# A change to a kernel

A Trainium2 kernel in Tile for eight cores. Each change is traced through the code before it is run; then its result is given, and at the end why.

## The inputs

From the reference program:

~~~python
kernel_name = 'mk_macaron_d1_jaxref_r8_6e96cd'
~~~

The reference program's inputs, by name, type and shape, before any split over the cores:

~~~text
L0_attn_x: bfloat16 [4, 1024, 256]
L0_attn_WQ: bfloat16 [2048, 256]
L0_attn_bQ: bfloat16 [2048]
L0_attn_WK: bfloat16 [512, 256]
L0_attn_bK: bfloat16 [512]
L0_attn_WV: bfloat16 [512, 256]
L0_attn_bV: bfloat16 [512]
L0_attn_proj: bfloat16 [2048, 256]
L0_ffn_w_gate_router: bfloat16 [8, 256]
L0_ffn_w_gate_proj: bfloat16 [8, 96, 256]
L0_ffn_w_up_proj: bfloat16 [8, 96, 256]
L0_ffn_w_down_proj: bfloat16 [8, 256, 96]
~~~

## The kernel

This version passes the check below. Lines that stand in the diff are not repeated here, as marked.

~~~python
from contextlib import ExitStack
import numpy as np
import ml_dtypes
import concourse.bass as bass
from concourse import mybir
from concourse.libnrt import (
    TRN2_NUM_CORES_PER_NODE,
    PhysicalAddress,
    get_dma_mask_from_physical,
    logical_to_physical_core_id,
)
from concourse.kernels.custom_comms.operand import DstId, remote_transfer
BF = mybir.dt.bfloat16
F32 = mybir.dt.float32
U32 = mybir.dt.uint32
ACT = mybir.ActivationFunctionType
ALU = mybir.AluOpType
AX = mybir.AxisListType
NODE = TRN2_NUM_CORES_PER_NODE
EIGHT = ("core_a", "core_b", "hbm")
NEG = -1.0e30
def input_shard_spec():
    return {
        "L0_attn_x": (("core_a", "core_b"), None, None),
# ... lines 25 to 32 stand in the diff
    WQ, bQ, WK = ins["L0_attn_WQ"], ins["L0_attn_bQ"], ins["L0_attn_WK"]
    WV, bV, PJ = ins["L0_attn_WV"], ins["L0_attn_bV"], ins["L0_attn_proj"]
    WR, WG = ins["L0_ffn_w_gate_router"], ins["L0_ffn_w_gate_proj"]
# ... lines 36 to 347 stand in the diff
~~~

## The check

Each version is built for the chip and then run in the instruction-level simulator with its race detector on. The run must end, and the outputs must be finite and agree with the reference within bounds. A version can fail by a data race, a semaphore race, a deadlock, NaN or inf, wrong values, a read of memory that it has not written, or a refusal by the build. The simulator fills memory that was never written with NaN and refuses most reads of bytes that still belong to an earlier tile. Tile gives a tile its slot at its first write; tiles of one tag take their slots in the order in which the code first writes them, while other ready work may be reordered; a deadlock over slots is found when the kernel is built. The race detector takes semaphore waits and drains, with what follows from them, as order. Queue order serves between TensorE's matmuls and transposes, except in the row-tile case below; on another engine it does not order a compute instruction's write after an earlier compute instruction's read, whatever the distance. It also counts as data races, when nothing orders them, two engines on one PSUM bank and 32-partition quadrant, reads included; two matmuls from different row tiles of one tiling mode into one bank and quadrant; and two Pool instructions in which different Q7 cores both read or both write the same 16 partitions, the cores being counted from each operand's start partition. A wait on an engine's compute instruction covers its earlier compute instructions. Most reads of SBUF or PSUM bytes last written under another tensor's name are refused, padding included.

## Change 1, to the kernel above

~~~diff
--- before.py
+++ after.py
@@ -25,8 +25,6 @@
         "L0_attn_WQ": (None, EIGHT),
         "L0_attn_proj": (None, EIGHT),
     }
-def _bc(ap, n):
-    return ap.unsqueeze(2).broadcast(2, n) if hasattr(ap, "broadcast") else ap
 def kernel(tc, ins, outs):
     nc = tc.nc
     x_d = ins["L0_attn_x"]
@@ -36,312 +34,384 @@
     WU, WD = ins["L0_ffn_w_up_proj"], ins["L0_ffn_w_down_proj"]
     out_d = outs[0]
     bf = ml_dtypes.bfloat16
-    c_np = np.zeros((128, 256), np.float32)
+    c_np = np.zeros((128, 272), np.float32)
     c_np[:, :128] = np.eye(128)
     q, k = np.arange(128)[:, None], np.arange(128)[None, :]
-    c_np[:, 128:] = np.where(k > q, NEG, 0.0)
+    c_np[:, 128:256] = np.where(k > q, NEG, 0.0)
+    c_np[:, 256:264] = np.arange(8)[None, :]
     const_d = nc.inline_tensor(c_np.astype(bf), "const_it")
     pm_np = np.zeros((2, 128, 128), np.float32)
     pm_np[0] = NEG
     pmask_d = nc.inline_tensor(pm_np.astype(bf), "const_pm")
     sel_np = (np.arange(768)[None, :] // 96 == np.arange(8)[:, None]).astype(bf)
     sel_d = nc.inline_tensor(sel_np, "const_sel")
-    io_np = np.tile(np.arange(8, dtype=np.float32)[None, None, :], (128, 4, 1))
-    io_d = nc.inline_tensor(io_np, "const_iota")
     groups = [list(range(8))]
     with (
         tc.sbuf_pool(name="const", bufs=1) as cp,
         tc.sbuf_pool(name="work", bufs=1) as wp,
         tc.sbuf_pool(name="rot", bufs=3) as rp,
+        tc.psum_pool(name="ps", bufs=1) as psp,
     ):
+        def ps(shape, dt, tag):
+            return psp.tile(shape, dt, name=tag, bufs={"A": 2, "B": 2, "T": 2}[tag])
         share = wp.tile([128, 160], BF, name="share")
         every = wp.tile([128, 8, 160], BF, name="every")
-        peerT = wp.tile([128, 2, 512], BF, name="peerT")
-        gath = wp.tile([128, 8, 1024], BF, name="gath")
-        nc.gpsimd.memset(gath[:], 0.0)
+        peerT = [wp.tile([128, 2, 256], BF, name=f"peerT{h}") for h in range(2)]
+        gath = [wp.tile([128, 8, 2, 256], BF, name=f"gath{h}") for h in range(2)]
+        gw = [g[:].rearrange("p r j d -> p (r j d)").with_dtype(F32) if hasattr(g[:], "with_dtype") else g[:] for g in gath]
+        nc.vector.memset(gw[0], 0.0)
+        nc.gpsimd.memset(gw[1], 0.0)
         es = ExitStack()
-        cc = es.enter_context(tc.collective(replica_groups=groups, shared_outs=[every[:], peerT[:], gath[:]], sems=3))
+        cc = es.enter_context(
+            tc.collective(
+                replica_groups=groups,
+                shared_outs=[every[:], peerT[0][:], peerT[1][:], gath[0][:], gath[1][:]],
+                sems=5,
+            )
+        )
         pid = nc.sync.partition_id()
         par = pid % 2
-        xt = cp.tile([128, 4, 256], BF, name="xt")
-        nc.sync.dma_start(
-            out=xt[:],
-            in_=x_d[0].rearrange("(j two p) d -> two p j d", two=2, p=128)[bass.ds(par, 1)].rearrange("o p j d -> (o p) j d"),
-        )
-        cst = cp.tile([128, 256], BF, name="cst")
+        xt = [cp.tile([128, 2, 256], BF, name=f"xt{h}") for h in range(2)]
+        for h in range(2):
+            nc.sync.dma_start(
+                out=xt[h][:],
+                in_=x_d[0, h * 512 : (h + 1) * 512].rearrange("(j two p) d -> two p j d", two=2, p=128)[bass.ds(par, 1)].rearrange("o p j d -> (o p) j d"),
+            )
+        cst = cp.tile([128, 272], BF, name="cst")
         nc.scalar.dma_start(out=cst[:], in_=const_d[:, :])
-        ident, tri = cst[:, 0:128], cst[:, 128:256]
+        ident, tri, iot = cst[:, 0:128], cst[:, 128:256], cst[:, 256:264]
+        wg_n = cp.tile([128, 6, 256], BF, name="wg_n")
+        nc.scalar.dma_start(out=wg_n[:], in_=WG.rearrange("e f d -> (e f) d").rearrange("(c p) d -> p c d", p=128))
+        wu_n = cp.tile([128, 6, 256], BF, name="wu_n")
+        nc.sync.dma_start(out=wu_n[:], in_=WU.rearrange("e f d -> (e f) d").rearrange("(c p) d -> p c d", p=128))
         wr_n = cp.tile([8, 256], BF, name="wr_n")
         nc.scalar.dma_start(out=wr_n[:], in_=WR[:, :])
         sel = cp.tile([8, 768], BF, name="sel")
         nc.scalar.dma_start(out=sel[:], in_=sel_d[:, :])
-        iot = cp.tile([128, 4, 8], F32, name="iot")
-        nc.scalar.dma_start(out=iot[:], in_=io_d[:, :, :])
-        wg_n = cp.tile([128, 6, 256], BF, name="wg_n")
-        nc.sync.dma_start(out=wg_n[:], in_=WG.rearrange("e f d -> (e f) d").rearrange("(c p) d -> p c d", p=128))
-        wu_n = cp.tile([128, 6, 256], BF, name="wu_n")
-        nc.sync.dma_start(out=wu_n[:], in_=WU.rearrange("e f d -> (e f) d").rearrange("(c p) d -> p c d", p=128))
         wd_n = cp.tile([128, 2, 8, 96], BF, name="wd_n")
         for t in range(2):
-            nc.scalar.dma_start(out=wd_n[:, t], in_=WD[:, t * 128 : (t + 1) * 128, :].rearrange("e p f -> p e f"))
-        pmask = cp.tile([128, 128], BF, name="pmask")
-        nc.sync.dma_start(out=pmask[:], in_=pmask_d[bass.ds(par, 1)].rearrange("o p d -> (o p) d"))
+            (nc.scalar if t else nc.sync).dma_start(out=wd_n[:, t], in_=WD[:, t * 128 : (t + 1) * 128, :].rearrange("e p f -> p e f"))
         wq = cp.tile([128, 16, 33], BF, name="wq")
         nc.sync.dma_start(out=wq[:, :, 0:32], in_=WQ.rearrange("(n p) d -> p n d", p=128))
         wk = cp.tile([128, 4, 256], BF, name="wk")
-        nc.sync.dma_start(out=wk[:], in_=WK.rearrange("(n p) d -> p n d", p=128))
-        wv = cp.tile([128, 4, 256], BF, name="wv")
-        nc.sync.dma_start(out=wv[:], in_=WV.rearrange("(n p) d -> p n d", p=128))
-        pj = cp.tile([128, 16, 32], BF, name="pj")
-        nc.sync.dma_start(out=pj[:], in_=PJ.rearrange("(n p) d -> p n d", p=128))
+        nc.scalar.dma_start(out=wk[:], in_=WK.rearrange("(n p) d -> p n d", p=128))
         bqv = cp.tile([20, 128], BF, name="bqv")
         nc.sync.dma_start(out=bqv[0:16, :], in_=bQ.rearrange("(n p) -> n p", p=128))
         nc.sync.dma_start(out=bqv[16:20, :], in_=bV.rearrange("(n p) -> n p", p=128))
-        mhalf = cp.tile([128, 4], F32, name="mhalf")
+        wv = cp.tile([128, 4, 256], BF, name="wv")
+        nc.scalar.dma_start(out=wv[:], in_=WV.rearrange("(n p) d -> p n d", p=128))
+        pj = cp.tile([128, 16, 32], BF, name="pj")
+        nc.sync.dma_start(out=pj[:], in_=PJ.rearrange("(n p) d -> p n d", p=128))
+        pmask = cp.tile([128, 128], BF, name="pmask")
+        nc.sync.dma_start(out=pmask[:], in_=pmask_d[bass.ds(par, 1)].rearrange("o p d -> (o p) d"))
+        mhalf = cp.tile([128, 2], F32, name="mhalf")
         nc.gpsimd.memset(mhalf[:], -0.5)
-        wgT = cp.tile([128, 2, 768], BF, name="wgT")
-        wuT = cp.tile([128, 2, 768], BF, name="wuT")
+        V = [[wp.tile([128, 2, 257], BF, name=f"V{s}{h}") for h in range(2)] for s in range(2)]
+        for s in range(2):
+            for h in range(2):
+                nc.gpsimd.memset(V[s][h][:, :, 256:257], 1.0)
+        wgT = cp.tile([128, 2, 6, 128], BF, name="wgT")
+        wuT = cp.tile([128, 2, 6, 128], BF, name="wuT")
         wdT = cp.tile([128, 6, 256], BF, name="wdT")
         wrT = cp.tile([128, 2, 8], BF, name="wrT")
         bT = cp.tile([128, 20], BF, name="bT")
-        res = [cp.tile([128, 4, 256], F32, name=f"res{i}") for i in range(2)]
-        fin = wp.tile([128, 4, 256], BF, name="fin")
-        def layernorm_T(src, xn, xnT, psp):
-            st = rp.tile([128, 4, 6], F32, name="st")
-            mv = rp.tile([128, 4, 2], F32, name="mv")
-            for j in range(4):
+        cT = cp.tile([128, 2, 1], F32, name="cT")
+        res0 = [wp.tile([128, 2, 256], F32, name=f"res0{h}") for h in range(2)]
+        res0d = [wp.tile([128, 2, 256], F32, name=f"res0d{h}") for h in range(2)]
+        res1 = [wp.tile([128, 2, 256], F32, name=f"res1{h}") for h in range(2)]
+        fin = [wp.tile([128, 2, 256], BF, name=f"fin{h}") for h in range(2)]
+        xnT = [[wp.tile([128, 2, 256], BF, name=f"xnT{l}{h}") for h in range(2)] for l in range(3)]
+        def weight_T(wn, wT_, eng):
+            for g in range(2):
+                pw = ps([128, 2, 3, 128], BF, "A" if eng else "B")
+                for i in range(3):
+                    for t in range(2):
+                        nc.tensor.transpose(pw[:, t, i, :], wn[:, g * 3 + i, t * 128 : (t + 1) * 128], ident)
+                (nc.vector.tensor_copy if eng else nc.scalar.copy)(out=wT_[:, :, g * 3 : g * 3 + 3, :], in_=pw[:])
+        def down_T():
+            for g in range(2):
+                pw = ps([128, 3, 2, 128], BF, "B")
+                for i in range(3):
+                    for t in range(2):
+                        wdf = wd_n[:, t].rearrange("p e f -> p (e f)")
+                        nc.tensor.transpose(pw[:, i, t, :], wdf[:, (g * 3 + i) * 128 : (g * 3 + i + 1) * 128], ident)
+                nc.scalar.copy(out=wdT[:, g * 3 : g * 3 + 3, :], in_=pw[:].rearrange("p i t f -> p i (t f)"))
+        def router_T():
+            pr = ps([128, 2, 8], BF, "T")
+            for t in range(2):
+                nc.tensor.transpose(pr[:, t, :], wr_n[:, t * 128 : (t + 1) * 128], ident[0:8, 0:8])
+            nc.vector.tensor_copy(out=wrT[:], in_=pr[:])
+        def layernorm(src, dstT):
+            st = rp.tile([128, 2, 6], F32, name="st")
+            mv = rp.tile([128, 2, 2], F32, name="mv")
+            for j in range(2):
                 nc.vector.bn_stats(out=st[:, j, :], in_=src[:, j, :])
                 nc.vector.bn_aggr(out=mv[:, j, :], in_=st[:, j, :])
-            ve = rp.tile([128, 4], F32, name="ve")
+            ve = rp.tile([128, 2], F32, name="ve")
             nc.gpsimd.tensor_scalar(out=ve[:], in0=mv[:, :, 1], scalar1=1e-5, scalar2=None, op0=ALU.add)
-            rs = rp.tile([128, 4], F32, name="rs")
+            rs = rp.tile([128, 2], F32, name="rs")
             nc.gpsimd.tensor_tensor(out=rs[:], in0=ve[:], in1=mhalf[:], op=ALU.pow)
-            ps = psp.tile([128, 2, 512], BF, name="tp")
-            for j in range(4):
+            pt = ps([128, 2, 256], BF, "T")
+            xn = rp.tile([128, 2, 256], BF, name="xn")
+            for j in range(2):
                 nc.vector.tensor_scalar(
                     out=xn[:, j, :], in0=src[:, j, :], scalar1=mv[:, j, 0:1], scalar2=rs[:, j : j + 1],
                     op0=ALU.subtract, op1=ALU.mult,
                 )
                 for t in range(2):
-                    nc.tensor.transpose(ps[:, t, j * 128 : (j + 1) * 128], xn[:, j, t * 128 : (t + 1) * 128], ident)
-            for t in range(2):
-                nc.vector.tensor_copy(out=xnT[:, t, :], in_=ps[:, t, :])
-        def ffn(xnT, src, dst, psp, first):
-            if first:
-                pr = psp.tile([128, 2, 8], BF, name="tp")
-                for t in range(2):
-                    nc.tensor.transpose(pr[:, t, :], wr_n[:, t * 128 : (t + 1) * 128], ident[0:8, 0:8])
-                nc.vector.tensor_copy(out=wrT[:], in_=pr[:])
-            sc_ps = psp.tile([128, 4, 8], F32, name="mm")
-            for j in range(4):
+                    nc.tensor.transpose(pt[:, t, j * 128 : (j + 1) * 128], xn[:, j, t * 128 : (t + 1) * 128], ident)
+            nc.vector.tensor_copy(out=dstT[:], in_=pt[:])
+        def router(xT):
+            sc = ps([128, 2, 8], F32, "B")
+            for j in range(2):
                 for t in range(2):
                     nc.tensor.matmul(
-                        sc_ps[:, j, :], lhsT=xnT[:, t, j * 128 : (j + 1) * 128], rhs=wrT[:, t, :],
+                        sc[:, j, :], lhsT=xT[:, t, j * 128 : (j + 1) * 128], rhs=wrT[:, t, :],
                         start=(t == 0), stop=(t == 1),
                     )
-            sc = rp.tile([128, 4, 8], F32, name="sc")
-            nc.vector.tensor_copy(out=sc[:], in_=sc_ps[:])
-            m8 = rp.tile([128, 4, 8], F32, name="m8")
-            ix = rp.tile([128, 4, 8], U32, name="ix")
-            for j in range(4):
-                nc.vector.max(out=m8[:, j, :], in_=sc[:, j, :])
-                nc.vector.max_index(out=ix[:, j, :], in_max=m8[:, j, :], in_values=sc[:, j, :])
-            ixf = rp.tile([128, 4, 2], F32, name="ixf")
+            m8 = rp.tile([128, 2, 8], F32, name="m8")
+            ix = rp.tile([128, 2, 8], U32, name="ix")
+            ss = rp.tile([128, 2, 8], F32, name="ss")
+            nc.vector.tensor_copy(out=ss[:], in_=sc[:])
+            for j in range(2):
+                nc.vector.max(out=m8[:, j, :], in_=ss[:, j, :])
+                nc.vector.max_index(out=ix[:, j, :], in_max=m8[:, j, :], in_values=ss[:, j, :])
+            ixf = rp.tile([128, 2, 2], F32, name="ixf")
             nc.vector.tensor_copy(out=ixf[:], in_=ix[:, :, 0:2])
-            dl = rp.tile([128, 4, 1], F32, name="dl")
+            dl = rp.tile([128, 2, 1], F32, name="dl")
             nc.vector.tensor_tensor(out=dl[:], in0=m8[:, :, 0:1], in1=m8[:, :, 1:2], op=ALU.subtract)
-            th = rp.tile([128, 4, 1], F32, name="th")
+            th = rp.tile([128, 2, 1], F32, name="th")
             nc.scalar.activation(out=th[:], in_=dl[:], func=ACT.Tanh, scale=0.5)
-            p1 = rp.tile([128, 4, 1], F32, name="p1")
-            nc.vector.tensor_scalar(out=p1[:], in0=th[:], scalar1=0.25, scalar2=0.25, op0=ALU.mult, op1=ALU.add)
-            p2 = rp.tile([128, 4, 1], F32, name="p2")
-            nc.vector.tensor_scalar(out=p2[:], in0=th[:], scalar1=-0.25, scalar2=0.25, op0=ALU.mult, op1=ALU.add)
-            e1 = rp.tile([128, 4, 8], F32, name="e1")
-            e2 = rp.tile([128, 4, 8], F32, name="e2")
-            wt = rp.tile([128, 4, 8], BF, name="wt")
-            for j in range(4):
-                nc.vector.tensor_scalar(out=e1[:, j, :], in0=iot[:, j, :], scalar1=ixf[:, j, 0:1], scalar2=p1[:, j, :], op0=ALU.is_equal, op1=ALU.mult)
-                nc.vector.tensor_scalar(out=e2[:, j, :], in0=iot[:, j, :], scalar1=ixf[:, j, 1:2], scalar2=p2[:, j, :], op0=ALU.is_equal, op1=ALU.mult)
-            nc.vector.tensor_tensor(out=wt[:], in0=e1[:], in1=e2[:], op=ALU.add)
-            wT_ps = psp.tile([8, 512], BF, name="tp")
-            for j in range(4):
-                nc.tensor.transpose(wT_ps[:, j * 128 : (j + 1) * 128], wt[:, j, :], ident)
-            wT = rp.tile([8, 512], BF, name="wT")
-            nc.vector.tensor_copy(out=wT[:], in_=wT_ps[:])
-            o_ps = psp.tile([128, 4, 256], F32, name="o", bufs=1)
+            pp = rp.tile([128, 2, 2], F32, name="pp")
+            nc.vector.tensor_scalar(out=pp[:, :, 0:1], in0=th[:], scalar1=0.25, scalar2=0.25, op0=ALU.mult, op1=ALU.add)
+            nc.vector.tensor_scalar(out=pp[:, :, 1:2], in0=th[:], scalar1=-0.25, scalar2=0.25, op0=ALU.mult, op1=ALU.add)
+            e = rp.tile([128, 4, 8], F32, name="e")
+            nc.vector.tensor_tensor(
+                out=e[:], in0=iot.unsqueeze(1).broadcast_to([128, 4, 8]),
+                in1=ixf[:].rearrange("p a b -> p (a b)").unsqueeze(2).broadcast_to([128, 4, 8]), op=ALU.is_equal,
+            )
+            e2 = rp.tile([128, 2, 2, 8], F32, name="e2")
+            nc.vector.tensor_tensor(
+                out=e2[:].rearrange("p a b e -> p (a b) e"), in0=e[:],
+                in1=pp[:].rearrange("p a b -> p (a b)").unsqueeze(2).broadcast_to([128, 4, 8]), op=ALU.mult,
+            )
+            wt = rp.tile([128, 2, 8], BF, name="wt")
+            nc.vector.tensor_tensor(out=wt[:], in0=e2[:, :, 0, :], in1=e2[:, :, 1, :], op=ALU.add)
+            wps = ps([8, 256], BF, "T")
+            for j in range(2):
+                nc.tensor.transpose(wps[:, j * 128 : (j + 1) * 128], wt[:, j, :], ident)
+            wT = rp.tile([8, 256], BF, name="wT")
+            nc.scalar.copy(out=wT[:], in_=wps[:])
+            return wT
+        def gate_up(xT):
+            ms = []
+            for g in range(3):
+                gu = ps([128, 2, 2, 256], F32, "A")
+                for side, wT_ in ((0, wgT), (1, wuT)):
+                    for i in range(2):
+                        for t in range(2):
+                            nc.tensor.matmul(
+                                gu[:, side, i, :], lhsT=wT_[:, t, 2 * g + i, :], rhs=xT[:, t, :],
+                                start=(i == 0 and t == 0), stop=(t == 1), skip_group_check=True,
+                            )
+                sg = rp.tile([128, 2, 256], BF, name="sg")
+                nc.scalar.activation(out=sg[:], in_=gu[:, 0], func=ACT.Silu)
+                m = rp.tile([128, 2, 256], BF, name="m", bufs=6)
+                nc.vector.tensor_tensor(out=m[:], in0=gu[:, 1], in1=sg[:], op=ALU.mult)
+                ms.append(m)
+            return ms
+        def weighted(ms, wT):
+            hs = []
+            for g in range(3):
+                w = ps([128, 2, 256], F32, "B")
+                for i in range(2):
+                    c = 2 * g + i
+                    nc.tensor.matmul(w[:, i, :], lhsT=sel[:, c * 128 : (c + 1) * 128], rhs=wT[:], start=(i == 0), stop=True, skip_group_check=True)
+                ws = rp.tile([128, 2, 256], BF, name="ws")
+                nc.scalar.copy(out=ws[:], in_=w[:])
+                hh = rp.tile([128, 2, 256], BF, name="h", bufs=6)
+                nc.vector.tensor_tensor(out=hh[:], in0=ms[g][:], in1=ws[:], op=ALU.mult)
+                hs.append(hh)
+            return hs
+        def down(hs, resid):
+            o = ps([128, 2, 256], F32, "B")
+            if resid is not None:
+                for j in range(2):
+                    nc.tensor.matmul(o[:, j, :], lhsT=ident, rhs=resid[:, j, :], start=(j == 0), stop=False, skip_group_check=True)
             for c in range(6):
-                cs = slice(c * 128, (c + 1) * 128)
-                if first:
-                    for wn, wT_, eng in ((wg_n, wgT, 0), (wu_n, wuT, 1)):
-                        pw = psp.tile([128, 2, 128], BF, name="tp")
-                        for t in range(2):
-                            nc.tensor.transpose(pw[:, t, :], wn[:, c, t * 128 : (t + 1) * 128], ident)
-                        (nc.vector.tensor_copy if eng else nc.scalar.copy)(out=wT_[:, :, cs], in_=pw[:])
-                    pw = psp.tile([128, 2, 128], BF, name="tp")
-                    for t in range(2):
-                        wdf = wd_n[:, t].rearrange("p e f -> p (e f)")
-                        nc.tensor.transpose(pw[:, t, :], wdf[:, cs], ident)
-                    nc.vector.tensor_copy(out=wdT[:, c, :], in_=pw[:].rearrange("p t f -> p (t f)"))
-                g = psp.tile([128, 512], F32, name="mm")
-                u = psp.tile([128, 512], F32, name="mm")
-                w = psp.tile([128, 512], F32, name="mm")
-                for t in range(2):
-                    nc.tensor.matmul(g[:], lhsT=wgT[:, t, cs], rhs=xnT[:, t, :], start=(t == 0), stop=(t == 1))
-                for t in range(2):
-                    nc.tensor.matmul(u[:], lhsT=wuT[:, t, cs], rhs=xnT[:, t, :], start=(t == 0), stop=(t == 1))
-                nc.tensor.matmul(w[:], lhsT=sel[:, cs], rhs=wT[:], start=True, stop=True)
-                gs = rp.tile([128, 512], BF, name="gs")
-                nc.scalar.activation(out=gs[:], in_=g[:], func=ACT.Silu)
-                ws = rp.tile([128, 512], BF, name="ws")
-                nc.scalar.copy(out=ws[:], in_=w[:])
-                uw = rp.tile([128, 512], BF, name="uw")
-                nc.vector.tensor_tensor(out=uw[:], in0=u[:], in1=ws[:], op=ALU.mult)
-                h = rp.tile([128, 512], BF, name="h")
-                nc.gpsimd.tensor_tensor(out=h[:], in0=uw[:], in1=gs[:], op=ALU.mult)
-                for j in range(4):
+                for j in range(2):
                     nc.tensor.matmul(
-                        o_ps[:, j, :], lhsT=h[:, j * 128 : (j + 1) * 128], rhs=wdT[:, c, :],
-                        start=(c == 0 and j % 2 == 0), stop=(c == 5), skip_group_check=True,
+                        o[:, j, :], lhsT=hs[c // 2][:, c % 2, j * 128 : (j + 1) * 128], rhs=wdT[:, c, :],
+                        start=(resid is None and c == 0 and j == 0), stop=(c == 5), skip_group_check=True,
                     )
-            for j in range(4):
-                nc.vector.tensor_tensor(out=dst[:, j, :], in0=o_ps[:, j, :], in1=src[:, j, :], op=ALU.add)
-        xn = wp.tile([128, 4, 256], BF, name="xn")
-        xnT = wp.tile([128, 2, 512], BF, name="xnT")
-        with tc.psum_pool(name="ps0", bufs=1) as psp0:
-            class P0:
-                @staticmethod
-                def tile(shape, dt, name, bufs=None):
-                    return psp0.tile(shape, dt, name=name, bufs=bufs or {"tp": 1, "mm": 5}[name])
-            layernorm_T(xt, xn, xnT, P0)
-            ffn(xnT, xt, res[0], P0, True)
-            pb = P0.tile([128, 20], BF, name="tp")
-            nc.tensor.transpose(pb[:], bqv[:], ident[0:20, 0:20])
-            nc.vector.tensor_copy(out=bT[:], in_=pb[:])
-            nc.vector.tensor_copy(out=wq[:, :, 32:33], in_=bT[:, 0:16].unsqueeze(2))
-            cT = cp.tile([128, 2, 1], F32, name="cT")
-            for t in range(2):
-                pa = P0.tile([128, 33], F32, name="mm")
-                for n in range(16):
-                    nc.tensor.matmul(pa[:], lhsT=wk[:, n % 4, t * 128 : (t + 1) * 128], rhs=wq[:, n, :], start=(n == 0), stop=(n == 15))
-                nc.vector.tensor_copy(out=share[:, t * 32 : (t + 1) * 32], in_=pa[:, 0:32])
-                nc.vector.tensor_copy(out=cT[:, t, :], in_=pa[:, 32:33])
-                pv = P0.tile([128, 32], F32, name="mm")
-                for n in range(16):
-                    nc.tensor.matmul(pv[:], lhsT=wv[:, n % 4, t * 128 : (t + 1) * 128], rhs=pj[:, n, :], start=(n == 0), stop=(n == 15))
-                nc.vector.tensor_scalar(out=share[:, 64 + t * 32 : 96 + t * 32], in0=pv[:], scalar1=128.0 ** -0.5, scalar2=None, op0=ALU.mult)
-            bVb = cp.tile([128, 4, 128], BF, name="bVb")
-            nc.vector.tensor_copy(out=bVb[:], in_=bT[:, 16:20].unsqueeze(2).broadcast_to([128, 4, 128]))
-            pd = P0.tile([128, 32], F32, name="mm")
-            for n in range(16):
-                nc.tensor.matmul(pd[:], lhsT=bVb[:, n % 4, :], rhs=pj[:, n, :], start=(n == 0), stop=(n == 15))
-            nc.vector.tensor_scalar(out=share[:, 128:160], in0=pd[:], scalar1=128.0 ** -0.5, scalar2=None, op0=ALU.mult)
-        cc.remote_dma_broadcast_einops(every[:], share[:], remote_sem=cc.sems[0], repeat="R p f -> S p R f")
-        cc.wait_inc(cc.sems[0], 16, acquire=[every[:]])
-        xn1 = wp.tile([128, 4, 256], BF, name="xn1")
-        ownT = wp.tile([128, 2, 512], BF, name="ownT")
-        with tc.psum_pool(name="ps1", bufs=1) as psp1:
-            class P1:
-                @staticmethod
-                def tile(shape, dt, name, bufs=None):
-                    return psp1.tile(shape, dt, name=name, bufs=bufs or {"tp": 2, "mm": 2, "s": 2}[name])
-            layernorm_T(res[0], xn1, ownT, P1)
+            return o
+        weight_T(wg_n, wgT, 0)
+        router_T()
+        layernorm(xt[0], xnT[0][0])
+        weight_T(wu_n, wuT, 1)
+        layernorm(xt[1], xnT[0][1])
+        wTa = router(xnT[0][0])
+        ma = gate_up(xnT[0][0])
+        down_T()
+        wTb = router(xnT[0][1])
+        ha = weighted(ma, wTa)
+        mb = gate_up(xnT[0][1])
+        o = down(ha, xt[0])
+        layernorm(o, xnT[1][0])
+        nc.scalar.copy(out=res0[0][:], in_=o[:])
+        def exchange(h):
             for arm in tc.SwitchCoreId([mybir.EngineType.Pool], n=NODE):
                 pa_ = PhysicalAddress.from_phys(arm.pa.phys ^ 1)
                 cc.remote_dma_fused([
                     remote_transfer(
                         dst_ids=[DstId(rid=pa_.rid, pnc=pa_.pnc)],
                         dma_engine_mask=0xFFFF,
-                        remote_sem=cc.sems[1].sem,
-                        src=ownT[:].rearrange("p t n -> p (t n)"),
-                        dst=peerT[:].rearrange("p t n -> p (t n)"),
+                        remote_sem=cc.sems[1 + h].sem,
+                        src=xnT[1][h][:].rearrange("p t n -> p (t n)"),
+                        dst=peerT[h][:].rearrange("p t n -> p (t n)"),
                     )
                 ])
-            cc.wait_inc(cc.sems[1], 16, acquire=[peerT[:]])
-            ev = every[:]
-            AT = wp.tile([128, 2, 256], BF, name="AT")
-            aT_c = wp.tile([128, 2, 256], BF, name="aT_c")
-            Bm = wp.tile([128, 2, 256], BF, name="Bm")
-            for t in range(2):
-                nc.vector.tensor_copy(out=aT_c[:, t, :].rearrange("p (r f) -> p r f", r=8), in_=ev[:, :, t * 32 : (t + 1) * 32])
-                nc.vector.tensor_copy(out=Bm[:, t, :].rearrange("p (r f) -> p r f", r=8), in_=ev[:, :, 64 + t * 32 : 96 + t * 32])
-            dv = wp.tile([128, 256], BF, name="dv")
-            nc.vector.tensor_copy(out=dv[:].rearrange("p (r f) -> p r f", r=8), in_=ev[:, :, 128:160])
-            pat = P1.tile([128, 2, 256], BF, name="tp")
+            cc.wait_inc(cc.sems[1 + h], 16, acquire=[peerT[h][:]], expected_ns=4000)
+        pb = ps([128, 20], BF, "T")
+        nc.tensor.transpose(pb[:], bqv[:], ident[0:20, 0:20])
+        nc.vector.tensor_copy(out=bT[:], in_=pb[:])
+        nc.vector.tensor_copy(out=wq[:, :, 32:33], in_=bT[:, 0:16].unsqueeze(2))
+        bVb = cp.tile([128, 4, 128], BF, name="bVb")
+        nc.vector.tensor_copy(out=bVb[:], in_=bT[:, 16:20].unsqueeze(2).broadcast_to([128, 4, 128]))
+        pa = ps([128, 2, 33], F32, "B")
+        for t in range(2):
+            for n in range(16):
+                nc.tensor.matmul(pa[:, t, :], lhsT=wk[:, n % 4, t * 128 : (t + 1) * 128], rhs=wq[:, n, :], start=(n == 0 and t == 0), stop=(n == 15), skip_group_check=True)
+        nc.vector.tensor_copy(out=share[:, 0:64].rearrange("p (t f) -> p t f", t=2), in_=pa[:, :, 0:32])
+        nc.vector.tensor_copy(out=cT[:], in_=pa[:, :, 32:33])
+        pv = ps([128, 3, 32], F32, "B")
+        for t in range(3):
+            for n in range(16):
+                lh = wv[:, n % 4, t * 128 : (t + 1) * 128] if t < 2 else bVb[:, n % 4, :]
+                nc.tensor.matmul(pv[:, t, :], lhsT=lh, rhs=pj[:, n, :], start=(n == 0 and t == 0), stop=(n == 15), skip_group_check=True)
+        nc.vector.tensor_scalar(out=share[:, 64:160], in0=pv[:].rearrange("p t f -> p (t f)"), scalar1=128.0 ** -0.5, scalar2=None, op0=ALU.mult)
+        cc.remote_dma_broadcast_einops(every[:], share[:], remote_sem=cc.sems[0], repeat="R p f -> S p R f")
+        cc.wait_inc(cc.sems[0], 16, acquire=[every[:]])
+        exchange(0)
+        hb = weighted(mb, wTb)
+        o = down(hb, xt[1])
+        layernorm(o, xnT[1][1])
+        nc.scalar.copy(out=res0[1][:], in_=o[:])
+        exchange(1)
+        ev = every[:]
+        AT = wp.tile([128, 2, 256], BF, name="AT")
+        pat = ps([128, 2, 256], BF, "T")
+        aTc = wp.tile([128, 2, 256], BF, name="aTc")
+        nc.vector.tensor_copy(
+            out=aTc[:].rearrange("p t (r f) -> p t r f", r=8),
+            in_=ev[:, :, 0:64].rearrange("p r (t f) -> p t r f", t=2),
+        )
+        for t in range(2):
+            for s in range(2):
+                nc.tensor.transpose(pat[:, t, s * 128 : (s + 1) * 128], aTc[:, s, t * 128 : (t + 1) * 128], ident)
+        nc.vector.tensor_copy(out=AT[:], in_=pat[:])
+        Bm = [ev[:, :, 64 + s * 32 : 96 + s * 32] for s in range(2)]
+        for h in range(2):
+            for j in range(2):
+                nc.gpsimd.tensor_tensor(
+                    out=res0d[h][:, j, :].rearrange("p (r f) -> p r f", r=8),
+                    in0=res0[h][:, j, :].rearrange("p (r f) -> p r f", r=8), in1=ev[:, :, 128:160], op=ALU.add,
+                )
+        ownT = xnT[1]
+        qT = [wp.tile([128, 2, 256], BF, name=f"qT{h}") for h in range(2)]
+        def queries(h):
+            pq = ps([128, 2, 256], F32, "B")
             for t in range(2):
                 for s in range(2):
-                    nc.tensor.transpose(pat[:, t, s * 128 : (s + 1) * 128], aT_c[:, s, t * 128 : (t + 1) * 128], ident)
-            nc.vector.tensor_copy(out=AT[:], in_=pat[:])
-            qT = wp.tile([128, 2, 512], BF, name="qT")
+                    nc.tensor.matmul(pq[:, t, :], lhsT=AT[:, s, t * 128 : (t + 1) * 128], rhs=ownT[h][:, s, :], start=(s == 0 and t == 0), stop=(s == 1), skip_group_check=True)
             for t in range(2):
-                pq = P1.tile([128, 512], F32, name="mm")
+                nc.scalar.activation(out=qT[h][:, t, :], in_=pq[:, t, :], func=ACT.Identity, bias=cT[:, t, :])
+        def values(side, h):
+            kT = (ownT, peerT)[side][h]
+            pvv = ps([128, 2, 256], F32, "B")
+            for j in range(2):
                 for s in range(2):
-                    nc.tensor.matmul(pq[:], lhsT=AT[:, s, t * 128 : (t + 1) * 128], rhs=ownT[:, s, :], start=(s == 0), stop=(s == 1))
-                nc.vector.tensor_scalar(out=qT[:, t, :], in0=pq[:], scalar1=cT[:, t, :], scalar2=None, op0=ALU.add)
-            V = wp.tile([128, 2, 4, 257], BF, name="V")
-            nc.gpsimd.memset(V[:, :, :, 256:257], 1.0)
-            def values(side, kT):
-                for j in range(4):
-                    pvv = P1.tile([128, 256], F32, name="mm")
+                    nc.tensor.matmul(pvv[:, j, :].rearrange("p (r f) -> p r f", r=8), lhsT=kT[:, s, j * 128 : (j + 1) * 128], rhs=Bm[s], start=(s == 0 and j == 0), stop=(s == 1), skip_group_check=True)
+            nc.scalar.copy(out=V[side][h][:, :, 0:256], in_=pvv[:])
+        def attend(j):
+            h, jj = j // 2, j % 2
+            n = (j + 1) * 128
+            S = ps([128, 2, 512], F32, "A")
+            for side, kT, mk in ((0, ownT, tri), (1, peerT, pmask[:])):
+                for i in range(h + 1):
+                    w = min(256, n - i * 256)
                     for s in range(2):
-                        nc.tensor.matmul(pvv[:], lhsT=kT[:, s, j * 128 : (j + 1) * 128], rhs=Bm[:, s, :], start=(s == 0), stop=(s == 1))
-                    nc.vector.tensor_tensor(out=V[:, side, j, 0:256], in0=pvv[:], in1=dv[:], op=ALU.add)
-            values(0, ownT)
-            values(1, peerT)
-            for j in range(4):
-                n = (j + 1) * 128
-                js = slice(j * 128, n)
-                S = P1.tile([128, 2, 512], F32, name="s")
-                for side, kT, mk in ((0, ownT, tri), (1, peerT, pmask[:])):
-                    for s in range(2):
-                        nc.tensor.matmul(S[:, side, 0:n], lhsT=qT[:, s, js], rhs=kT[:, s, 0:n], start=(s == 0), stop=False, skip_group_check=True)
-                    nc.tensor.matmul(S[:, side, js], lhsT=ident, rhs=mk, start=False, stop=True, skip_group_check=True)
-                nm = rp.tile([128, 1], F32, name="nm")
-                nc.vector.tensor_reduce(out=nm[:], in_=S[:, :, 0:n], axis=AX.XY, op=ALU.max, negate=True)
-                Pm = rp.tile([128, 2, 512], BF, name="Pm")
-                nc.scalar.activation(out=Pm[:, :, 0:n], in_=S[:, :, 0:n], func=ACT.Exp, bias=nm[:])
-                pT = P1.tile([128, 2, 512], BF, name="tp")
-                for side in range(2):
-                    for i in range(j + 1):
-                        nc.tensor.transpose(pT[:, side, i * 128 : (i + 1) * 128], Pm[:, side, i * 128 : (i + 1) * 128], ident)
-                PT = rp.tile([128, 2, 512], BF, name="PT")
-                nc.vector.tensor_copy(out=PT[:, :, 0:n], in_=pT[:, :, 0:n])
-                po = P1.tile([128, 257], F32, name="mm")
-                for side in range(2):
-                    for i in range(j + 1):
-                        nc.tensor.matmul(po[:], lhsT=PT[:, side, i * 128 : (i + 1) * 128], rhs=V[:, side, i, :], start=(side == 0 and i == 0), stop=(side == 1 and i == j))
-                ri = rp.tile([128, 1], F32, name="ri")
-                nc.vector.reciprocal(out=ri[:], in_=po[:, 256:257])
-                nc.vector.scalar_tensor_tensor(out=res[1][:, j, :], in0=po[:, 0:256], scalar=ri[:], in1=res[0][:, j, :], op0=ALU.mult, op1=ALU.add)
-        xn2 = wp.tile([128, 4, 256], BF, name="xn2")
-        xn2T = wp.tile([128, 2, 512], BF, name="xn2T")
-        with tc.psum_pool(name="ps2", bufs=1) as psp2:
-            class P2:
-                @staticmethod
-                def tile(shape, dt, name, bufs=None):
-                    return psp2.tile(shape, dt, name=name, bufs=bufs or {"tp": 1, "mm": 5}[name])
-            layernorm_T(res[1], xn2, xn2T, P2)
-            ffn(xn2T, res[1], fin, P2, False)
-        for arm in tc.SwitchCoreId([mybir.EngineType.Pool], n=4 * NODE):
-            par4 = arm.node_id_4 & 1
-            rank = arm.logical % 8
-            dst = logical_to_physical_core_id(arm.logical - rank, par4, trn_type="TRN2")
-            pa_ = PhysicalAddress.from_phys(dst)
-            m = get_dma_mask_from_physical(arm.pa.phys, dst)
-            eng = [e for e in range(16) if m >> e & 1][:8]
-            cc.remote_dma_fused([
-                remote_transfer(
-                    dst_ids=[DstId(rid=pa_.rid, pnc=pa_.pnc)],
-                    dma_engine_mask=sum(1 << e for e in eng),
-                    remote_sem=cc.sems[2].sem,
-                    src=fin[:].rearrange("p j d -> p (j d)"),
-                    dst=gath[:, rank, :],
-                )
-            ])
-            if rank == 0:
-                cc.wait_inc(cc.sems[2], 64, acquire=[gath[:]])
+                        nc.tensor.matmul(
+                            S[:, side, i * 256 : i * 256 + w], lhsT=qT[h][:, s, jj * 128 : (jj + 1) * 128], rhs=kT[i][:, s, 0:w],
+                            start=(s == 0 and i == 0), stop=False, skip_group_check=True,
+                        )
+                nc.tensor.matmul(S[:, side, n - 128 : n], lhsT=ident, rhs=mk, start=False, stop=True, skip_group_check=True)
+            nm = rp.tile([128, 1], F32, name="nm")
+            nc.vector.tensor_reduce(out=nm[:], in_=S[:, :, 0:n], axis=AX.XY, op=ALU.max, negate=True)
+            Pm = rp.tile([128, 2, 512], BF, name="Pm")
+            nc.scalar.activation(out=Pm[:, :, 0:n], in_=S[:, :, 0:n], func=ACT.Exp, bias=nm[:])
+            pT = ps([128, 2, 512], BF, "T")
+            for side in range(2):
+                for i in range(j + 1):
+                    nc.tensor.transpose(pT[:, side, i * 128 : (i + 1) * 128], Pm[:, side, i * 128 : (i + 1) * 128], ident)
+            PT = rp.tile([128, 2, 512], BF, name="PT")
+            nc.vector.tensor_copy(out=PT[:, :, 0:n], in_=pT[:, :, 0:n])
+            po = ps([128, 257], F32, "B")
+            for side in range(2):
+                for i in range(j + 1):
+                    nc.tensor.matmul(po[:], lhsT=PT[:, side, i * 128 : (i + 1) * 128], rhs=V[side][i // 2][:, i % 2, :], start=(side == 0 and i == 0), stop=(side == 1 and i == j))
+            ri = rp.tile([128, 1], F32, name="ri")
+            nc.vector.reciprocal(out=ri[:], in_=po[:, 256:257])
+            nc.vector.scalar_tensor_tensor(out=res1[h][:, jj, :], in0=po[:, 0:256], scalar=ri[:], in1=res0d[h][:, jj, :], op0=ALU.mult, op1=ALU.add)
+        queries(0)
+        values(0, 0)
+        values(1, 0)
+        attend(0)
+        attend(1)
+        queries(1)
+        values(0, 1)
+        layernorm(res1[0], xnT[2][0])
+        values(1, 1)
+        attend(2)
+        attend(3)
+        def gather(h):
+            for arm in tc.SwitchCoreId([mybir.EngineType.Pool], n=4 * NODE):
+                par4 = arm.node_id_4 & 1
+                rank = arm.logical % 8
+                dst = logical_to_physical_core_id(arm.logical - rank, par4, trn_type="TRN2")
+                pa_ = PhysicalAddress.from_phys(dst)
+                m = get_dma_mask_from_physical(arm.pa.phys, dst)
+                eng = [e for e in range(16) if m >> e & 1][:8]
+                cc.remote_dma_fused([
+                    remote_transfer(
+                        dst_ids=[DstId(rid=pa_.rid, pnc=pa_.pnc)],
+                        dma_engine_mask=sum(1 << e for e in eng),
+                        remote_sem=cc.sems[3 + h].sem,
+                        src=fin[h][:],
+                        dst=gath[h][:, rank],
+                    )
+                ])
+                if rank == 0:
+                    cc.wait_inc(cc.sems[3 + h], 64, acquire=[gath[h][:]])
+        wTa = router(xnT[2][0])
+        ma = gate_up(xnT[2][0])
+        ha = weighted(ma, wTa)
+        layernorm(res1[1], xnT[2][1])
+        wTb = router(xnT[2][1])
+        mb = gate_up(xnT[2][1])
+        o = down(ha, None)
+        nc.vector.tensor_tensor(out=fin[0][:], in0=o[:], in1=res1[0][:], op=ALU.add)
+        gather(0)
+        hb = weighted(mb, wTb)
+        o = down(hb, None)
+        nc.vector.tensor_tensor(out=fin[1][:], in0=o[:], in1=res1[1][:], op=ALU.add)
+        gather(1)
         es.close()
-        for r in range(8):
-            (nc.sync if r % 2 else nc.scalar).dma_start(
-                out=out_d[r // 2].rearrange("(j two p) d -> two p j d", two=2, p=128)[r % 2],
-                in_=gath[:, r, :].rearrange("p (j d) -> p j d", j=4),
-            )
+        for h in range(2):
+            for j in range(2):
+                for p in range(2):
+                    row = h * 512 + j * 256 + p * 128
+                    (nc.sync if p else nc.scalar).dma_start(
+                        out=out_d[:, row : row + 128, :].rearrange("b p d -> p b d"),
+                        in_=gath[h][:].rearrange("q (b two) j d -> q two b j d", two=2)[:, p, :, j, :],
+                    )
~~~

### Trace

1. The hunks in the diff's order.
 - `_bc` is deleted and has no use in the printed code.
 - `c_np` grows to 272 columns with 0..7 at 256:264; the `io_d` tensor is dropped.
 - One PSUM pool `ps` with tags A, B and T, two bufs each, replaces three phase pools.
 - `peerT`, `gath`, `xt`, `xnT`, residuals, `fin` and `V` are split into halves. `sems` goes from 3 to 5.
 - Weight loads are reordered; weight transposes are grouped by three.
 - Router, gate/up, weighting and down projection become functions over 256 tokens; the residual may enter through an identity matmul.
 - `exchange(h)` uses sems 1 and 2; `gather(h)` uses sems 3 and 4.
 - `dv` moves from `V` to `res0d`; `Bm` becomes a direct view of `every`.
 - The output DMAs are re-indexed.

2. PSUM space. The largest A tile is `[128, 2, 2, 256]` or `[128, 2, 512]` F32, 4096 bytes, two banks; two bufs take four. B peaks at `[128, 2, 256]` F32, 2048 bytes; two bufs take two. T peaks at `[128, 2, 512]` BF, 2048 bytes; two more. The total is exactly 8 banks, so it fits.

3. Do the slots deadlock? B order runs: `wg` transposes twice, `sc`, `down_T` twice, `sc`, three `w`, `o`, `pa`, `pv`, three `w`, `o`, and so on. Each B tile is filled, then consumed by a vector or scalar instruction whose inputs need no later B tile. `down(ha, ...)` needs `hs`, already in SBUF. Layernorm of `o` takes a T slot while holding B, and T holders need only SBUF. `m` has 6 slots: the third batch `ma` reuses slots freed by `weighted(ma, wTa)`, earlier in the code. `h` works likewise, and at most two of the three `wT` slots are live. No cycle forms.

4. Start flags. In `gate_up`, `gu[:, side]` is one bank of 2×256 fp32. `start=(i == 0 and t == 0)` clears it; i=1, t=0 finds clear bits and overwrites, t=1 adds. This is the one-clear, disjoint-column idiom the Trainium skill's PSUM page gives. `pa`, `pv`, `pq`, `pvv` and `w` follow it. `down` with `resid` starts at the identity matmul j=0; j=1 overwrites; c=0..5 all have start False since `resid is None` is false. With `None`, c=0, j=0 starts. `sc` starts again at j=1, but by then the j=0 group is complete, so clearing only its bits loses nothing.

5. Attention, `attend(0)`: n=128, i=0 only, w=128, mask at 0:128. `attend(2)`: h=1, n=384; i=0 w=256, i=1 w=128; mask at 256:384. `attend(3)`: w=256 twice, mask at 384:512. Each side is its own bank, started once. Reads use `0:n`, all written. Among the `attend` calls, `kT[1]` and `V[s][1]` are first needed at `attend(2)`, after `values(0, 1)` and `values(1, 1)`; `queries(1)` precedes too. Nothing unwritten is read. `V[:, :, 256:257]` comes from the Pool memset and 0:256 from the scalar copy.

6. Does moving `dv` change values? Formerly P·(v+dv)/ΣP + res0. Now P·v/ΣP + (res0 + dv); column 256 of ones yields ΣP, so both agree apart from rounding. `res0d` adds `ev[:, :, 128:160]` over `(r f)`, the same layout as the old copy. Both are SBUF operands on Pool, starting at partition 0, so each core keeps its own partitions.

7. Router. `e` has rows (j, k) from `ixf` `p (a b)`; `iot` broadcasts 0..7, exact in bf16. `e2` multiplies by `pp` in the same order, and `wt` sums k=0 and k=1. Same values as e1+e2 before. `wps` is `[8, 256]`, matching `sel[:, c*128:...]` with K=8.

8. Transposes. `wT_[:, t, 2g+i, :]` corresponds to chunk c, filled by `wn[:, g*3+i]`. `hs[c // 2][:, c % 2]` pairs with `wdT[:, c]`. `AT` uses `aTc[:, s, t*128:]`, and `aTc[p,t,r,f] = ev[p,r,t*32+f]`, as before. bf16 outputs have even, unit-step runs.

9. Operands. `bn_stats` and `tensor_scalar` on `o` read PSUM on VectorE with SBUF scalars. `hh` has both inputs in SBUF; `m` and `fin` have one in PSUM. Pool touches no PSUM: `ve` and `rs` read `mv`. `Identity` with `bias=cT[:, t, :]` is a per-partition F32 operand. `o` is read by VectorE and then ScalarE on one bank; Tile serializes two engines in one bank.

10. Could a semaphore wait be met by the wrong increments? `exchange(0)` waits `cc.sems[1]` for 16, `exchange(1)` waits `cc.sems[2]` for 16, each with one sender over mask 0xFFFF. `gather(h)`: eight ranks with eight engines each give 64 on `cc.sems[3 + h]`. Indices 0..4 fit `sems=5`. No semaphore is shared.

11. Cross-core wait. Pool blocks at sem 1 while `layernorm(o, xnT[1][1])` still needs Pool for `ve`. The peer sends half 0 before waiting on it, and that send does not depend on half 1 here. Rank 0 blocking in `gather(0)` holds no other rank, since only rank 0 waits. Progress continues.

12. Output. Rank r = 2b + two. `[:, p, :, j, :]` picks parity p as `q b d`; rows `h*512 + j*256 + p*128` equal the old (2h+j)*256 + p*128. Input halves match that split. Reads of `gath` follow `es.close()`, and ranks other than 0 read the memset zeros.

13. The memset view: `with_dtype(F32)` on 4096 bf16 per partition should give 2048 words over 8192 bytes. Whether that call halves the count is not printed, nor is support for `expected_ns`. Neither can be settled here.

14. Weighing: no printed line yields a fault. The riskiest new access is TensorE reading `ev[:, :, 64 + s*32 : ...]` directly from remotely written memory; `cc.wait_inc(cc.sems[0], 16, acquire=[every[:]])` closes it. Residual doubt lies in the builder calls of step 13. The forecast is that the version passes.

Verdict before the run: it passes the check (chance of passing: 77 in 100).

### Result

The version passed the check.

## Why change 1 passed

A near version was refused by the build:

~~~text
AssertionError: expected contiguous dims after the partition dim: ap=[[4096, 128], [512, 2], [1, 256]]
~~~

From that version to this one:

~~~diff
--- before.py
+++ after.py
@@ -58,6 +58,6 @@
         every = wp.tile([128, 8, 160], BF, name="every")
         peerT = [wp.tile([128, 2, 256], BF, name=f"peerT{h}") for h in range(2)]
-        gath = [wp.tile([128, 4, 2, 2, 256], BF, name=f"gath{h}") for h in range(2)]
-        gw = [g[:].rearrange("p b j t d -> p (b j t d)").with_dtype(F32) if hasattr(g[:], "with_dtype") else g[:] for g in gath]
+        gath = [wp.tile([128, 8, 2, 256], BF, name=f"gath{h}") for h in range(2)]
+        gw = [g[:].rearrange("p r j d -> p (r j d)").with_dtype(F32) if hasattr(g[:], "with_dtype") else g[:] for g in gath]
         nc.vector.memset(gw[0], 0.0)
         nc.gpsimd.memset(gw[1], 0.0)
@@ -389,5 +389,5 @@
                         remote_sem=cc.sems[3 + h].sem,
                         src=fin[h][:],
-                        dst=gath[h][:, rank // 2, :, rank % 2, :],
+                        dst=gath[h][:, rank],
                     )
                 ])
@@ -409,7 +409,9 @@
         es.close()
         for h in range(2):
-            for b in range(4):
-                (nc.sync if b % 2 else nc.scalar).dma_start(
-                    out=out_d[b, h * 512 : (h + 1) * 512].rearrange("(q p) d -> p q d", p=128),
-                    in_=gath[h][:, b].rearrange("p j t d -> p (j t) d"),
-                )
+            for j in range(2):
+                for p in range(2):
+                    row = h * 512 + j * 256 + p * 128
+                    (nc.sync if p else nc.scalar).dma_start(
+                        out=out_d[:, row : row + 128, :].rearrange("b p d -> p b d"),
+                        in_=gath[h][:].rearrange("q (b two) j d -> q two b j d", two=2)[:, p, :, j, :],
+                    )
~~~

The near version broke at the last exchange. `gather(h)` writes each rank's half into rank 0 with `dst=gath[h][:, rank]`. With `gath` shaped `[128, 8, 2, 256]`, that slice is one run of 2 × 256 = 512 elements per partition.

The near version used `[128, 4, 2, 2, 256]` and `dst=gath[h][:, rank // 2, :, rank % 2, :]`. There `j` steps over both parities, 2 × 256 = 512 elements, while each inner run has only 256. This is exactly the message's `[[4096, 128], [512, 2], [1, 256]]`, refused with "expected contiguous dims after the partition dim". The deciding rule comes from the message.

Keeping the landing area rank-major moves the reordering to the local output DMAs. Their source `[:, p, :, j, :]` steps 1024 elements over `b` and takes 256-element runs, and the build accepted it. Batch `b`, parity `p` is rank 2b + p, and the row `h * 512 + j * 256 + p * 128` is where that rank's tokens came from.

The count also holds: eight ranks with eight engines give the 64 in `cc.wait_inc(cc.sems[3 + h], 64, acquire=[gath[h][:]])`, which delays later accesses of that `gath`.

On a chip. No chip run of this version is shown, and a pass in the simulator leaves that open.

The trace in hindsight. The forecast was right. Step 12 came nearest: it proved the rank and row mapping of the output, but no step tested whether the remote destination `gath[h][:, rank]` is contiguous, and step 14 placed the riskiest access elsewhere, at the `ev` operand.

Step 11 is false in "Pool blocks at sem 1" and "Rank 0 blocking in `gather(0)`": these `wait_inc` calls use the default form, execute nothing and hold no engine. Later accesses of `peerT[h]` or `gath[h]` wait. Its "only rank 0 waits" is not exact either: after the join of the arms every rank's output DMAs wait for the largest count, 64, up to which the join pads the ranks that announced none. Step 9 says that `rs` reads `mv`; it reads `ve` and `mhalf`, which are also in SBUF, so its conclusion stands.

Recounting confirms 4 + 2 + 2 = 8 banks, 4096 bf16 elements as 8192 bytes or 2048 words, and 8 × 8 = 64.

Step 13 rested on unprinted builder calls; the pass settles that the build accepts `expected_ns` and the memset views, though not whether `with_dtype` halves the count.

To carry over. When an SBUF landing buffer of a `remote_transfer` in `cc.remote_dma_fused` is reshaped, write out the steps of each destination slice after the partition dim and check that they form one contiguous run; here the reordering belonged in the local output DMA.
